# A change to a kernel

A Trainium2 kernel in Tile for eight cores. Each change is traced through the code before it is run; then its result is given, and at the end why.

## The inputs

From the reference program:

~~~python
kernel_name = 'mk_adaln_ffn_d1_seqx_r4_6548fc'
~~~

The reference program's inputs, by name, type and shape, before any split over the cores:

~~~text
x: bfloat16 [2, 1024, 256]
cond_512: bfloat16 [2, 128]
L0_cond_W_dec: bfloat16 [128, 7710]
L0_cond_b_dec: bfloat16 [7710]
L0_cond_V: bfloat16 [30, 256]
L0_ffn_gate_w: bfloat16 [8, 256]
L0_ffn_lb_bias: bfloat16 [8]
L0_ffn_w1: bfloat16 [8, 256, 256]
L0_ffn_w2: bfloat16 [8, 256, 256]
L0_ffn_cfc: bfloat16 [256, 256]
L0_ffn_cproj: bfloat16 [256, 256]
~~~

## The kernel

This version passes the check below.

~~~python
from concourse import bass, mybir
from concourse.kernels.custom_comms.operand import DstId, remote_transfer
from concourse.libnrt import PhysicalAddress, get_dma_mask_from_physical, logical_to_physical_core_id
F32 = mybir.dt.float32
BF = mybir.dt.bfloat16
ALU = mybir.AluOpType
ACTF = mybir.ActivationFunctionType
ENG = mybir.EngineType
N_CORES = 8
ALL = ("core_a", "core_b", "hbm")
def input_shard_spec():
    return {
        "x": ("core_a", ("core_b", "hbm"), None),
        "L0_ffn_w1": (ALL, None, None),
        "L0_ffn_w2": (ALL, None, None),
        "L0_ffn_cfc": (ALL, None),
        "L0_ffn_cproj": (ALL, None),
    }
def _phys(arm, rank):
    return logical_to_physical_core_id(arm.logical - arm.logical % N_CORES + rank, arm.node_id_4 & 1, trn_type="TRN2")
def _engines(arm, src, dst):
    return get_dma_mask_from_physical(_phys(arm, src), _phys(arm, dst))
def _routes(arm, ranks, per):
    me, taken, found = arm.pa.phys, 0, {}
    todo = [(bin(get_dma_mask_from_physical(me, _phys(arm, d))).count("1"), d) for d in ranks]
    for _, d in sorted(todo):
        ph = _phys(arm, d)
        free = get_dma_mask_from_physical(me, ph) & ~taken
        mask = sum(1 << e for e in [e for e in range(16) if free >> e & 1][:per])
        taken |= mask
        pa = PhysicalAddress.from_phys(ph)
        found[d] = (DstId(rid=pa.rid, pnc=pa.pnc), mask)
    return found
def kernel(tc, ins, outs):
    nc = tc.nc
    x, cond, W, bdec, V = ins["x"], ins["cond_512"], ins["L0_cond_W_dec"], ins["L0_cond_b_dec"], ins["L0_cond_V"]
    gw, lb, w1, w2 = ins["L0_ffn_gate_w"], ins["L0_ffn_lb_bias"], ins["L0_ffn_w1"], ins["L0_ffn_w2"]
    cfc, cproj = ins["L0_ffn_cfc"], ins["L0_ffn_cproj"]
    out = outs[0]
    with tc.sbuf_pool(name="sb", bufs=1) as sb, tc.psum_pool(name="ps", bufs=1) as ps:
        def T(shape, name, dt=BF):
            return sb.tile(shape, dt, name=name)
        def P(shape, name, tag, dt=F32):
            return ps.tile(shape, dt, name=name, tag=tag)
        mm, tp = nc.tensor.matmul, nc.tensor.transpose
        vcopy, acopy = nc.vector.tensor_copy, nc.scalar.copy
        Ud = T([128, 2, 32], "Ud", F32)
        Ad = T([128, 2, 256], "Ad")
        Ash = T([32, 256], "Ash")
        wd0 = T([128, 8, 256], "wd0")
        wd1 = T([128, 8, 256], "wd1")
        cpd = T([128, 8, 64], "cpd")
        og = T([128, 2, 8, 256], "og")
        Wt = T([128, 960], "Wt")
        muT = T([128, 2], "muT")
        mown = T([128, 1], "mown")
        V_ = T([30, 256], "V_")
        gwn = T([8, 256], "gwn")
        w1n = T([128, 2, 256], "w1n")
        w2n = T([128, 2, 256], "w2n")
        cpn = T([32, 256], "cpn")
        xn = T([128, 2, 256], "xn")
        cfn = T([32, 256], "cfn")
        Wl = T([128, 32], "Wl")
        bdl = T([128, 32], "bdl")
        bd = T([128, 2, 32], "bd")
        Ut = T([128, 2, 32], "Ut", F32)
        lb17 = T([128, 17], "lb17")
        one = T([128, 1], "one")
        ident = T([128, 128], "ident")
        dz = T([128, 512], "dz")
        Uf = T([128, 8, 32], "Uf", F32)
        Uh = T([128, 2, 32], "Uh")
        Ul = T([128, 2, 32], "Ul")
        e30 = T([128, 32], "e30")
        VT = T([128, 2, 40], "VT")
        sg = T([128, 2, 9], "sg", F32)
        pe = T([128, 2, 8], "pe", F32)
        rd = T([128, 2, 1], "rd", F32)
        with tc.manual_schedule(engines={ENG.SP, ENG.Activation, ENG.Pool, ENG.DVE}):
            nc.vector.memset(dz[:], 0.0)
            nc.vector.memset(ident[:], 0.0)
            nc.vector.memset(bd[:], 0.0)
            nc.vector.memset(Wl[:], 0.0)
            nc.vector.memset(bdl[:], 0.0)
            nc.vector.memset(bdl[0:1, 30:31], 1.0)
            nc.scalar.preload_act_table_set("natural_log_exp_and_others")
            for arm in tc.SwitchCoreId([ENG.SP]):
                r = arm.logical % N_CORES
                nc.sync.dma_start(out=Wt[:], in_=W[:, r * 960:(r + 1) * 960])
            nc.scalar.dma_start(out=muT[:], in_=cond.rearrange("b m -> m b"))
            nc.sync.dma_start(out=xn[:], in_=x[0].rearrange("(t p) d -> p t d", p=128))
            nc.scalar.dma_start(out=V_[:], in_=V[:, :])
            nc.sync.dma_start(out=w2n[:], in_=w2[0].rearrange("(t p) h -> p t h", p=128))
            nc.sync.dma_start(out=w1n[:], in_=w1[0].rearrange("(t p) d -> p t d", p=128))
            for arm in tc.SwitchCoreId([ENG.SP]):
                b = arm.logical % N_CORES // 4
                nc.sync.dma_start(out=mown[:], in_=cond[b:b + 1, :].rearrange("b m -> m b"))
            nc.sync.dma_start(out=cfn[:], in_=cfc[:, :])
            nc.vector.memset(lb17[:], 0.0)
            nc.vector.memset(lb17[0:1, 16:17], 1e30)
            nc.sync.dma_start(out=lb17[0:1, 8:16], in_=lb[:].unsqueeze(0))
            nc.sync.dma_start(out=cpn[:], in_=cproj[:, :])
            nc.gpsimd.dma_start(out=gwn[:], in_=gw[:, :])
            nc.gpsimd.affine_select(out=ident[:], in_=ident[:], pattern=[[-1, 128]], compare_op=ALU.not_equal, fill=1.0, base=0, channel_multiplier=1)
            nc.gpsimd.dma_start(out=bd[:, :, 0:30], in_=bdec[0:7680].rearrange("(p t k) -> p t k", p=128, t=2))
            nc.gpsimd.dma_start(out=Wl[:, 0:30], in_=W[:, 7680:7710])
            nc.gpsimd.dma_start(out=bdl[0:1, 0:30], in_=bdec[7680:7710].unsqueeze(0))
            nc.vector.memset(Uf[:], 0.0)
            nc.vector.memset(e30[:], 0.0)
            nc.vector.memset(e30[0:1, 30:31], 1.0)
            nc.vector.memset(one[:], 1.0)
            nc.vector.memset(VT[:], 0.0)
            nc.vector.memset(sg[:], 1e-6)
        ob = T([128, 2, 256], "ob")
        w1T = T([128, 2, 256], "w1T")
        cT = T([128, 2, 64], "cT")
        As = T([32, 256], "As")
        Ss = T([32, 32], "Ss")
        ws0 = T([128, 256], "ws0")
        ws1 = T([128, 256], "ws1")
        xT = T([128, 2, 256], "xT")
        GT = T([32, 17], "GT", F32)
        z = T([128, 256], "z", F32)
        zb = T([32, 256], "zb")
        top = T([128, 2, 8], "top", F32)
        wt = T([128, 2, 10], "wt", F32)
        lw = T([128, 2, 10], "lw", F32)
        cap = T([128, 2, 9], "cap", F32)
        dg = T([128, 2, 128], "dg")
        sx = T([128, 2, 8, 32], "sx")
        zs = T([128, 2, 256], "zs")
        rsh = T([128, 2, 256], "rsh")
        hsh = T([128, 2, 256], "hsh")
        mu32 = T([128, 2, 16], "mu32")
        with tc.manual_schedule(engines={ENG.PE, ENG.DVE, ENG.Activation, ENG.Pool}):
            serial = iter(range(99))
            def dummy(n, tag, cols=256):
                pd = P([128, 512], f"pd{next(serial)}", tag)
                for _ in range(n):
                    mm(pd[:, 0:cols], lhsT=dz[:, 0:128], rhs=dz[:, 0:cols], start=True, stop=True)
            def turned(dst, src, b):
                for a in range(2):
                    mm(dst[:, a * 128:(a + 1) * 128], lhsT=src[:, a, b], rhs=ident[:], start=True, stop=True)
            halves = slice(0, 128), slice(128, 256)
            dummy(12, "po1")
            vcopy(mu32[:], muT[:].unsqueeze(2).to_broadcast([128, 2, 16]))
            psU = [P([128, 120], f"psU{half}", ("m0", "m1")[half]) for half in range(2)]
            for half, copy in enumerate((vcopy, acopy)):
                for j in range(4):
                    mm(psU[half][32 * j:32 * j + 32], lhsT=mu32[:].rearrange("m b c -> m (b c)"), rhs=Wt[:, 240 * j + 120 * half:240 * j + 120 * half + 120], start=True, stop=True, tile_position=(0, 32 * j))
                copy(Uf[:, 4 * half:4 * half + 4, 0:30], psU[half][:].rearrange("p (i k) -> p i k", k=30))
            for t, copy in enumerate((vcopy, acopy)):
                px = P([128, 256], f"px{t}", ("h0", "h1")[t])
                for a in range(2):
                    mm(px[:, halves[a]], lhsT=xn[:, a, t::2], rhs=ident[:], start=True, stop=True)
                copy(xT[:, t], px[:])
            p20 = P([128, 256], "pw20", "h2")
            turned(p20, w2n, halves[0])
            acopy(ws0[:], p20[:])
            psV = P([128, 2, 40], "psV", "m0", BF)
            for t in range(2):
                tp(psV[:, t, 0:30], V_[:, halves[t]], ident[0:30, 0:30])
                tp(psV[:, t, 32:40], gwn[:, halves[t]], ident[0:8, 0:8])
            vcopy(VT[:, :, 0:30], psV[:, :, 0:30])
            vcopy(VT[:, :, 32:40], psV[:, :, 32:40])
            pw1 = [P([128, 256], f"pw1{b}", ("h3", "h0")[b]) for b in range(2)]
            for b in range(2):
                turned(pw1[b], w1n, halves[b])
                acopy(w1T[:, b], pw1[b][:])
            with tc.collective(replica_groups=[list(range(8))], shared_outs=[Ud[:], Ad[:], Ash[:], wd0[:], wd1[:], cpd[:]], sems=10) as cc:
                i0 = cc.remote_dma_broadcast_einops(
                    Ud[:], Uf[0::4],
                    remote_sem=cc.sems[0], rearrange="R (j s) (p t) k -> s (R j p) t k", sizes={"t": 2, "j": 4})
                cc.wait_inc(cc.sems[0], i0, acquire=[Ud[:]])
                i2 = []
                i2.append(cc.remote_dma_broadcast_einops(wd0[:], ws0[:], remote_sem=cc.sems[5], local_sem=cc.sems[7], repeat="R p f -> S p R f"))
                nc.vector.tensor_tensor(out=Uh[:], in0=Ud[:], in1=bd[:], op=ALU.add)
                nc.gpsimd.tensor_tensor(out=Ut[:], in0=Ud[:], in1=bd[:], op=ALU.add)
                nc.vector.tensor_tensor(out=Ul[:], in0=Ut[:], in1=Uh[:], op=ALU.subtract)
                psZ = [P([128, 128], f"psZ{n}", ("m1", "po0")[n]) for n in range(2)]
                def zpart(u, rhs, **how):
                    for n in range(2):
                        for j in range(4):
                            mm(psZ[n][32 * j:32 * j + 32], lhsT=u, rhs=rhs(n), start=how.get("start", False), stop=how.get("stop", False), tile_position=(0, 32 * j))
                for t in range(2):
                    zpart(Uh[:, t], lambda n: xT[:, t, halves[n]], start=(t == 0))
                zpart(Wl[:], lambda n: mown[:].to_broadcast([128, 128]))
                zpart(bdl[:], lambda n: one[:].to_broadcast([128, 128]))
                for t in range(2):
                    zpart(Ul[:, t], lambda n: xT[:, t, halves[n]], stop=(t == 1))
                vcopy(z[:, 0:128], psZ[0][:])
                psG = P([32, 17], "psG", "m0")
                mm(psG[:], lhsT=e30[:], rhs=lb17[:], start=True, stop=False, skip_group_check=True)
                for t in range(2):
                    mm(psG[:, 0:16], lhsT=VT[:, t, 0:32], rhs=VT[:, t, 32:40].unsqueeze(1).to_broadcast([128, 2, 8]), start=False, stop=(t == 1), skip_group_check=True)
                acopy(GT[:], psG[:])
                acopy(z[:, 128:256], psZ[1][:])
                psA = P([32, 256], "psA", "po1")
                for t in range(2):
                    mm(psA[:], lhsT=VT[:, t, 0:32], rhs=w1T[:, t, :], start=(t == 0), stop=(t == 1))
                acopy(As[:], psA[:])
                p21 = P([128, 256], "pw21", "h0")
                turned(p21, w2n, halves[1])
                vcopy(ws1[:], p21[:])
                psL = [P([128, 17], f"psL{t}", ("h1", "h2")[t]) for t in range(2)]
                for t in range(2):
                    mm(psL[t][:], lhsT=z[0:32, t * 128:(t + 1) * 128], rhs=GT[:], start=True, stop=True)
                    nc.scalar.activation(out=pe[:, t, 0:8], in_=psL[t][:, 0:8], func=ACTF.Exp, scale=-1.0)
                pc = P([128, 2, 2, 32], "pc", "m1")
                for i, own in enumerate((cfn, cpn)):
                    for b in range(2):
                        mm(pc[:, i, b, :], lhsT=own[:, halves[b]], rhs=ident[0:32, 0:32], start=True, stop=True)
                acopy(cT[:], pc[:].rearrange("p i b c -> p i (b c)"))
                po = [P([128, 256], f"po{t}", f"po{t}") for t in range(2)]
                def residual(t):
                    mm(po[t][:], lhsT=ident[:], rhs=xn[:, t, :], start=True, stop=False, skip_group_check=True)
                residual(0)
                residual(1)
                dummy(3, "h3")
                psS = P([32, 32], "psS", "h0")
                for t in range(2):
                    mm(psS[:], lhsT=VT[:, t, 0:32], rhs=cT[:, 0, 32 * t:32 * t + 32], start=(t == 0), stop=(t == 1))
                dummy(5, "h3")
                vts, vstt, vrec = nc.vector.tensor_scalar, nc.vector.scalar_tensor_tensor, nc.vector.reciprocal
                chain = [
                    lambda t: nc.vector.max(out=top[:, t, :], in_=psL[t][:, 8:16]),
                    lambda t: vts(out=cap[:, t, :], in0=psL[t][:, 8:17], scalar1=top[:, t, 1:2], scalar2=1e-30, op0=ALU.is_ge, op1=ALU.max),
                    lambda t: vts(out=pe[:, t, 0:8], in0=pe[:, t, 0:8], scalar1=1e30, scalar2=1.0, op0=ALU.min, op1=ALU.add),
                    lambda t: vrec(out=sg[:, t, 0:8], in_=pe[:, t, 0:8]),
                    lambda t: vstt(out=wt[:, t, 0:9], in0=sg[:, t, :], scalar=1.0, in1=cap[:, t, :], op0=ALU.mult, op1=ALU.min, accum_out=wt[:, t, 9:10]),
                ]
                for i, t in ((2, 0), (0, 0), (3, 0), (1, 0), (2, 1), (0, 1), (4, 0), (3, 1), (1, 1), (4, 1)):
                    chain[i](t)
                experts = slice(0, 4), slice(4, 8)
                def root(t, g):
                    nc.scalar.activation(out=sx[:, t, experts[g], :], in_=lw[:, t, experts[g]].unsqueeze(2).to_broadcast([128, 4, 32]), func=ACTF.Exp, scale=0.5)
                def diagonal(t):
                    vts(out=dg[:, t, :], in0=ident[:], scalar1=rd[:, t, :], scalar2=None, op0=ALU.mult)
                for t in range(2):
                    nc.scalar.activation(out=lw[:, t, :], in_=wt[:, t, :], func=ACTF.Ln)
                    if t == 0:
                        acopy(Ss[:], psS[:])
                    nc.scalar.activation(out=rd[:, t, :], in_=lw[:, t, 9:10], func=ACTF.Exp, scale=-0.5)
                    for g in range(2):
                        root(t, g)
                    if t == 0:
                        diagonal(0)
                for arm in tc.SwitchCoreId([ENG.Pool]):
                    r = arm.logical % N_CORES
                    cc.remote_dma_fused([
                        remote_transfer(dst_ids=[to], dma_engine_mask=mask, remote_sem=cc.sems[1].sem, src=As[:], dst=Ad[32 * (r % 4):32 * (r % 4) + 32, r // 4, :])
                        for to, mask in _routes(arm, range(N_CORES), 2).values()], local_sem=cc.sems[2])
                i2.append(cc.remote_dma_broadcast_einops(wd1[:], ws1[:], remote_sem=cc.sems[6], local_sem=cc.sems[4], repeat="R p f -> S p R f"))
                i3 = cc.remote_dma_broadcast_einops(Ash[:].rearrange("p (r f) -> p r f", r=8), Ss[:], remote_sem=cc.sems[3], local_sem=cc.sems[8], repeat="R p f -> S p R f")
                i4 = cc.remote_dma_broadcast_einops(cpd[:], cT[:, 1], remote_sem=cc.sems[9], repeat="R p f -> S p R f")
                nc.gpsimd.tensor_copy(zb[:], z[0:32, :])
                cc.wait_inc(cc.sems[1], 16, acquire=[Ad[:]])
                cc.wait_inc(cc.sems[3], i3, acquire=[Ash[:]])
                cc.wait_inc(cc.sems[5], i2[0], acquire=[wd0[:]])
                cc.wait_inc(cc.sems[6], i2[1], acquire=[wd1[:]])
                cc.wait_inc(cc.sems[9], i4, acquire=[cpd[:]])
                cc.wait_inc(cc.sems[8], 16, acquire_for_writing=[Ss[:]])
                cc.wait_inc(cc.sems[2], 16, acquire_for_writing=[As[:]])
                cc.wait_inc(cc.sems[4], 16, acquire_for_writing=[ws1[:]])
                cc.wait_inc(cc.sems[7], 16, acquire_for_writing=[ws0[:]])
            def weight(t, gs, tag):
                psB = P([128, len(gs), 128], f"psB{t}{gs[0]}", tag)
                for i, g in enumerate(gs):
                    mm(psB[:, i, :], lhsT=sx[:, t, experts[g], :].rearrange("p j k -> p (j k)"), rhs=dg[:, t, :], start=True, stop=True)
                return psB
            def scale(t, gs, psB):
                nc.vector.tensor_tensor(out=zs[:, gs[0]:gs[0] + len(gs), halves[t]], in0=psB[:], in1=z[:, halves[t]].unsqueeze(1).to_broadcast([128, len(gs), 128]), op=ALU.mult)
            rr, hd = T([128, 2, 4, 2, 2, 128], "rr"), T([128, 2, 4, 2, 2, 128], "hd")
            def layer1(t, gs, tags):
                ph = [P([128, len(gs), 2, 128], f"ph{t}{gs[0]}{j}", tags[j]) for j in range(4)]
                for i, g in enumerate(gs):
                    for h in range(2):
                        for j in range(4):
                            mm(ph[j][:, i, h, :], lhsT=Ad[32 * j:32 * j + 32, g, halves[h]], rhs=zs[32 * j:32 * j + 32, g, halves[t]], start=True, stop=True)
                return [(rr[:, t, j, gs[0]:gs[0] + len(gs)], ph[j], hd[:, t, j, gs[0]:gs[0] + len(gs)]) for j in range(4)]
            def vrelu(u):
                vts(out=u[0], in0=u[1][:], scalar1=0.0, scalar2=None, op0=ALU.max)
            def relu(u):
                nc.scalar.activation(out=u[0], in_=u[1][:], func=ACTF.Relu)
            def square(u, eng=nc.vector):
                eng.tensor_tensor(out=u[2], in0=u[0], in1=u[0], op=ALU.mult)
            def layer2(t, g, j, last=False):
                for h in range(2):
                    mm(po[t][:], lhsT=hd[:, t, j, g, h, :], rhs=(wd0, wd1)[h][:, 4 * g + j, :], start=False, stop=(last and h == 1), skip_group_check=True)
            def shared2(t):
                for h in range(2):
                    mm(po[t][:], lhsT=hsh[:, h, halves[t]], rhs=cpd[:, :, 32 * h:32 * h + 32], start=False, stop=(t == 0 and h == 1), skip_group_check=True)
            pB0, pB1 = weight(0, [0], "m0"), weight(0, [1], "m1")
            dummy(3, "h3")
            scale(0, [0], pB0)
            scale(0, [1], pB1)
            diagonal(1)
            ua = layer1(0, [0], ["h0", "h1", "h2", "h3"])
            pB2 = weight(1, [0, 1], "m0")
            psh = P([128, 2, 256], "psh", "m1")
            for h in range(2):
                mm(psh[:, h, :], lhsT=Ash[:, halves[h]], rhs=zb[:], start=True, stop=True)
            ub = layer1(0, [1], ["h0", "h1", "h2", "m0"])
            relu(ua[0])
            vrelu(ua[1])
            relu(ua[2])
            square(ua[0])
            relu(ua[3])
            scale(1, [0, 1], pB2)
            for j in (1, 2, 3):
                square(ua[j])
            nc.scalar.activation(out=rsh[:], in_=psh[:], func=ACTF.Relu)
            nc.vector.tensor_tensor(out=hsh[:], in0=rsh[:], in1=rsh[:], op=ALU.mult)
            for j in range(4):
                relu(ub[j])
                square(ub[j])
            for j in range(3):
                layer2(0, 0, j)
            uc = layer1(1, [0, 1], ["h3", "m1", "h0", "h1"])
            layer2(0, 0, 3)
            relu(uc[0])
            square(uc[0], nc.gpsimd)
            vrelu(uc[3])
            relu(uc[1])
            relu(uc[2])
            for j in (3, 1, 2):
                square(uc[j])
            shared2(1)
            for j in range(4):
                layer2(0, 1, j)
            shared2(0)
            acopy(ob[:, 0, :], po[0][:])
            for j in (3, 1, 0, 2):
                for g in range(2):
                    layer2(1, g, j, j == 2 and g == 1)
            acopy(ob[:, 1, :], po[1][:])
        pieces = [(0, 0, 128)] + [(1, 0, 48), (1, 48, 96), (1, 96, 128)]
        with tc.collective(replica_groups=[list(range(8))], shared_outs=[og[:]], sems=len(pieces)) as cc:
            for arm in tc.SwitchCoreId([ENG.Pool, ENG.SP]):
                r = arm.logical % N_CORES
                if r:
                    pa = PhysicalAddress.from_phys(_phys(arm, 0))
                    for i, (t, lo, hi) in enumerate(pieces):
                        cc.remote_dma(og[lo:hi, t, r, :], ob[lo:hi, t, :], remote_sem=cc.sems[i], pid=pa.pnc, routing_id=pa.rid, dma_engine_mask=_engines(arm, r, 0))
                else:
                    total = sum(bin(_engines(arm, s, 0)).count("1") for s in range(1, N_CORES))
                    to = out.rearrange("b (r t p) d -> t p (b r) d", r=4, p=128)
                    cc.wait_entry_barrier(synchronizes=[og[:]])
                    with tc.manual_schedule(engines={ENG.SP}):
                        for i, (t, lo, hi) in enumerate(pieces):
                            if lo == 0:
                                nc.sync.dma_start(out=to[t, :, 0, :], in_=ob[:, t, :])
                            cc.wait_inc(cc.sems[i], total, acquire=[og[lo:hi, t]])
                            nc.sync.dma_start(out=to[t, lo:hi, 1:8, :], in_=og[lo:hi, t, 1:8])
~~~

## The check

Each version is built for the chip and then run in the instruction-level simulator with its race detector on. The run must end, and the outputs must be finite and agree with the reference within bounds. A version can fail by a data race, a semaphore race, a deadlock, NaN or inf, wrong values, a read of memory that it has not written, or a refusal by the build. The simulator fills memory that was never written with NaN and refuses most reads of bytes that still belong to an earlier tile. Tile gives a tile its slot at its first write; tiles of one tag take their slots in the order in which the code first writes them, while other ready work may be reordered; a deadlock over slots is found when the kernel is built.

## Change 1, to the kernel above

~~~diff
--- before.py
+++ after.py
@@ -114,7 +114,8 @@
             nc.vector.memset(sg[:], 1e-6)
         ob = T([128, 2, 256], "ob")
         w1T = T([128, 2, 256], "w1T")
-        cT = T([128, 2, 64], "cT")
+        cfT = T([128, 2, 32], "cfT")
+        cpT = T([128, 2, 32], "cpT")
         As = T([32, 256], "As")
         Ss = T([32, 32], "Ss")
         ws0 = T([128, 256], "ws0")
@@ -168,6 +169,9 @@
             for b in range(2):
                 turned(pw1[b], w1n, halves[b])
                 acopy(w1T[:, b], pw1[b][:])
+            pcf = P([128, 2, 32], "pcf", "h1")
+            for b in range(2):
+                mm(pcf[:, b, :], lhsT=cfn[:, halves[b]], rhs=ident[0:32, 0:32], start=True, stop=True)
             with tc.collective(replica_groups=[list(range(8))], shared_outs=[Ud[:], Ad[:], Ash[:], wd0[:], wd1[:], cpd[:]], sems=10) as cc:
                 i0 = cc.remote_dma_broadcast_einops(
                     Ud[:], Uf[0::4],
@@ -176,6 +180,7 @@
                 i2 = []
                 i2.append(cc.remote_dma_broadcast_einops(wd0[:], ws0[:], remote_sem=cc.sems[5], local_sem=cc.sems[7], repeat="R p f -> S p R f"))
                 nc.vector.tensor_tensor(out=Uh[:], in0=Ud[:], in1=bd[:], op=ALU.add)
+                vcopy(cfT[:], pcf[:])
                 nc.gpsimd.tensor_tensor(out=Ut[:], in0=Ud[:], in1=bd[:], op=ALU.add)
                 nc.vector.tensor_tensor(out=Ul[:], in0=Ut[:], in1=Uh[:], op=ALU.subtract)
                 psZ = [P([128, 128], f"psZ{n}", ("m1", "po0")[n]) for n in range(2)]
@@ -200,6 +205,10 @@
                 for t in range(2):
                     mm(psA[:], lhsT=VT[:, t, 0:32], rhs=w1T[:, t, :], start=(t == 0), stop=(t == 1))
                 acopy(As[:], psA[:])
+                psS = P([32, 32], "psS", "h3")
+                for t in range(2):
+                    mm(psS[:], lhsT=VT[:, t, 0:32], rhs=cfT[:, t, :], start=(t == 0), stop=(t == 1))
+                vcopy(Ss[:], psS[:])
                 p21 = P([128, 256], "pw21", "h0")
                 turned(p21, w2n, halves[1])
                 vcopy(ws1[:], p21[:])
@@ -207,21 +216,20 @@
                 for t in range(2):
                     mm(psL[t][:], lhsT=z[0:32, t * 128:(t + 1) * 128], rhs=GT[:], start=True, stop=True)
                     nc.scalar.activation(out=pe[:, t, 0:8], in_=psL[t][:, 0:8], func=ACTF.Exp, scale=-1.0)
-                pc = P([128, 2, 2, 32], "pc", "m1")
-                for i, own in enumerate((cfn, cpn)):
-                    for b in range(2):
-                        mm(pc[:, i, b, :], lhsT=own[:, halves[b]], rhs=ident[0:32, 0:32], start=True, stop=True)
-                acopy(cT[:], pc[:].rearrange("p i b c -> p i (b c)"))
+                pcp = P([128, 2, 32], "pcp", "m1")
+                for b in range(2):
+                    mm(pcp[:, b, :], lhsT=cpn[:, halves[b]], rhs=ident[0:32, 0:32], start=True, stop=True)
+                acopy(cpT[:], pcp[:])
                 po = [P([128, 256], f"po{t}", f"po{t}") for t in range(2)]
                 def residual(t):
                     mm(po[t][:], lhsT=ident[:], rhs=xn[:, t, :], start=True, stop=False, skip_group_check=True)
                 residual(0)
                 residual(1)
-                dummy(3, "h3")
-                psS = P([32, 32], "psS", "h0")
-                for t in range(2):
-                    mm(psS[:], lhsT=VT[:, t, 0:32], rhs=cT[:, 0, 32 * t:32 * t + 32], start=(t == 0), stop=(t == 1))
-                dummy(5, "h3")
+                dummy(4, "m0")
+                psh = [P([128, 256], f"psh{h}", ("h0", "h3")[h]) for h in range(2)]
+                for h in range(2):
+                    mm(psh[h][:], lhsT=Ash[:, halves[h]], rhs=zb[:], start=True, stop=True)
+                dummy(4, "m0")
                 vts, vstt, vrec = nc.vector.tensor_scalar, nc.vector.scalar_tensor_tensor, nc.vector.reciprocal
                 chain = [
                     lambda t: nc.vector.max(out=top[:, t, :], in_=psL[t][:, 8:16]),
@@ -235,26 +243,31 @@
                 experts = slice(0, 4), slice(4, 8)
                 def root(t, g):
                     nc.scalar.activation(out=sx[:, t, experts[g], :], in_=lw[:, t, experts[g]].unsqueeze(2).to_broadcast([128, 4, 32]), func=ACTF.Exp, scale=0.5)
+                def vrelu(u):
+                    vts(out=u[0], in0=u[1][:], scalar1=0.0, scalar2=None, op0=ALU.max)
+                def arelu(u):
+                    nc.scalar.activation(out=u[0], in_=u[1][:], func=ACTF.Relu)
                 def diagonal(t):
                     vts(out=dg[:, t, :], in0=ident[:], scalar1=rd[:, t, :], scalar2=None, op0=ALU.mult)
                 for t in range(2):
                     nc.scalar.activation(out=lw[:, t, :], in_=wt[:, t, :], func=ACTF.Ln)
-                    if t == 0:
-                        acopy(Ss[:], psS[:])
                     nc.scalar.activation(out=rd[:, t, :], in_=lw[:, t, 9:10], func=ACTF.Exp, scale=-0.5)
                     for g in range(2):
                         root(t, g)
                     if t == 0:
                         diagonal(0)
+                        vrelu((rsh[:, 0], psh[0]))
+                        arelu((rsh[:, 1], psh[1]))
                 for arm in tc.SwitchCoreId([ENG.Pool]):
                     r = arm.logical % N_CORES
                     cc.remote_dma_fused([
                         remote_transfer(dst_ids=[to], dma_engine_mask=mask, remote_sem=cc.sems[1].sem, src=As[:], dst=Ad[32 * (r % 4):32 * (r % 4) + 32, r // 4, :])
                         for to, mask in _routes(arm, range(N_CORES), 2).values()], local_sem=cc.sems[2])
+                i3 = cc.remote_dma_broadcast_einops(Ash[:].rearrange("p (r f) -> p r f", r=8), Ss[:], remote_sem=cc.sems[3], local_sem=cc.sems[8], repeat="R p f -> S p R f")
                 i2.append(cc.remote_dma_broadcast_einops(wd1[:], ws1[:], remote_sem=cc.sems[6], local_sem=cc.sems[4], repeat="R p f -> S p R f"))
-                i3 = cc.remote_dma_broadcast_einops(Ash[:].rearrange("p (r f) -> p r f", r=8), Ss[:], remote_sem=cc.sems[3], local_sem=cc.sems[8], repeat="R p f -> S p R f")
-                i4 = cc.remote_dma_broadcast_einops(cpd[:], cT[:, 1], remote_sem=cc.sems[9], repeat="R p f -> S p R f")
                 nc.gpsimd.tensor_copy(zb[:], z[0:32, :])
+                i4 = cc.remote_dma_broadcast_einops(cpd[:], cpT[:].rearrange("p b c -> p (b c)"), remote_sem=cc.sems[9], repeat="R p f -> S p R f")
+                nc.gpsimd.tensor_tensor(out=hsh[:], in0=rsh[:], in1=rsh[:], op=ALU.mult)
                 cc.wait_inc(cc.sems[1], 16, acquire=[Ad[:]])
                 cc.wait_inc(cc.sems[3], i3, acquire=[Ash[:]])
                 cc.wait_inc(cc.sems[5], i2[0], acquire=[wd0[:]])
@@ -279,10 +292,6 @@
                         for j in range(4):
                             mm(ph[j][:, i, h, :], lhsT=Ad[32 * j:32 * j + 32, g, halves[h]], rhs=zs[32 * j:32 * j + 32, g, halves[t]], start=True, stop=True)
                 return [(rr[:, t, j, gs[0]:gs[0] + len(gs)], ph[j], hd[:, t, j, gs[0]:gs[0] + len(gs)]) for j in range(4)]
-            def vrelu(u):
-                vts(out=u[0], in0=u[1][:], scalar1=0.0, scalar2=None, op0=ALU.max)
-            def relu(u):
-                nc.scalar.activation(out=u[0], in_=u[1][:], func=ACTF.Relu)
             def square(u, eng=nc.vector):
                 eng.tensor_tensor(out=u[2], in0=u[0], in1=u[0], op=ALU.mult)
             def layer2(t, g, j, last=False):
@@ -290,46 +299,39 @@
                     mm(po[t][:], lhsT=hd[:, t, j, g, h, :], rhs=(wd0, wd1)[h][:, 4 * g + j, :], start=False, stop=(last and h == 1), skip_group_check=True)
             def shared2(t):
                 for h in range(2):
-                    mm(po[t][:], lhsT=hsh[:, h, halves[t]], rhs=cpd[:, :, 32 * h:32 * h + 32], start=False, stop=(t == 0 and h == 1), skip_group_check=True)
+                    mm(po[t][:], lhsT=hsh[:, h, halves[t]], rhs=cpd[:, :, 32 * h:32 * h + 32], start=False, stop=False, skip_group_check=True)
             pB0, pB1 = weight(0, [0], "m0"), weight(0, [1], "m1")
-            dummy(3, "h3")
+            dummy(3, "h2")
             scale(0, [0], pB0)
+            diagonal(1)
             scale(0, [1], pB1)
-            diagonal(1)
             ua = layer1(0, [0], ["h0", "h1", "h2", "h3"])
             pB2 = weight(1, [0, 1], "m0")
-            psh = P([128, 2, 256], "psh", "m1")
-            for h in range(2):
-                mm(psh[:, h, :], lhsT=Ash[:, halves[h]], rhs=zb[:], start=True, stop=True)
-            ub = layer1(0, [1], ["h0", "h1", "h2", "m0"])
-            relu(ua[0])
-            vrelu(ua[1])
-            relu(ua[2])
-            square(ua[0])
-            relu(ua[3])
             scale(1, [0, 1], pB2)
+            for j in range(4):
+                arelu(ua[j])
+                square(ua[j])
+            shared2(0)
+            ub = layer1(0, [1], ["m1", "h0", "h1", "m0"])
+            for j in range(3):
+                arelu(ub[j])
+            square(ub[0])
+            vrelu(ub[3])
             for j in (1, 2, 3):
-                square(ua[j])
-            nc.scalar.activation(out=rsh[:], in_=psh[:], func=ACTF.Relu)
-            nc.vector.tensor_tensor(out=hsh[:], in0=rsh[:], in1=rsh[:], op=ALU.mult)
+                square(ub[j])
+            shared2(1)
             for j in range(4):
-                relu(ub[j])
-                square(ub[j])
-            for j in range(3):
                 layer2(0, 0, j)
-            uc = layer1(1, [0, 1], ["h3", "m1", "h0", "h1"])
-            layer2(0, 0, 3)
-            relu(uc[0])
+            uc = layer1(1, [0, 1], ["h2", "h3", "m1", "h0"])
+            arelu(uc[0])
             square(uc[0], nc.gpsimd)
             vrelu(uc[3])
-            relu(uc[1])
-            relu(uc[2])
+            arelu(uc[1])
+            arelu(uc[2])
             for j in (3, 1, 2):
                 square(uc[j])
-            shared2(1)
             for j in range(4):
-                layer2(0, 1, j)
-            shared2(0)
+                layer2(0, 1, j, j == 3)
             acopy(ob[:, 0, :], po[0][:])
             for j in (3, 1, 0, 2):
                 for g in range(2):
~~~

### Trace

**Step 1. The hunks in order.**
- Tiles: `cT` [128,2,64] is split into `cfT` and `cpT`, each [128,2,32] BF.
- Before the collective: two matmuls write `pcf` (tag h1) from `cfn`.
- Inside the collective: `vcopy(cfT[:], pcf[:])` goes on DVE. `psS` moves from h0 to h3, directly after `psA`, and DVE copies it to `Ss`.
- `pc` becomes `pcp` (tag m1), holding only the `cpn` half, and ACT copies it to `cpT`.
- Dummies move from h3 to m0. `psh` becomes two tiles, h0 and h3, and its matmuls `lhsT=Ash[:, halves[h]], rhs=zb[:]` move up between the dummies.
- `vrelu` and `arelu` are defined earlier, and the relus of `psh` into `rsh` run at t == 0.
- On Pool, the `Ss` broadcast moves before the `wd1` one, `zb` is copied before `i4`, and `hsh` is computed on Pool. All of this precedes the wait_incs.
- Tail: `shared2` moves earlier with `stop=False`; layer 2 of t = 0 stops at j == 3. Tags of `ub`, `uc` are redistributed.

**Step 2. `pcf` and `cfT`.** Tag h1 last held `px1`, read by `copy(xT[:, t], px[:])` on ACT before `pcf` is written. `pcf[:, b, :]` is 128 partitions by 32 columns, with K = 32 from `cfn[:, halves[b]]`. The two matmuls use disjoint columns and nothing accumulates. The copy to `cfT` precedes the `psS` matmuls. The next h1 tile, `psL0`, is written after that copy. This closes.

**Step 3. `psS` on h3.** The previous h3 tile is `pw1[0]`, read by `acopy(w1T[:, b], pw1[b][:])`. `psS` is [32,32], accumulated over t = 0 (start) and t = 1 (stop). The index changes from `cT[:, 0, 32*t:32*t+32]` to `cfT[:, t, :]`, the same data because the old rearrange put b outermost. `vcopy(Ss[:], psS[:])` frees h3 before `psh[1]`, and `Ss` is written before `i3` reads it.

**Step 4. `pcp` and `cpT`.** m1 last held `psZ0`, which `vcopy(z[:, 0:128], psZ[0][:])` empties. `cpT[:].rearrange("p b c -> p (b c)")` gives [128,64], matching the old `cT[:, 1]` and the 64 columns of each `cpd` slot. The layout agrees.

**Step 5. Who writes `zb` before the moved matmul reads it?** The moved lines are `mm(psh[h][:], lhsT=Ash[:, halves[h]], rhs=zb[:], start=True, stop=True)`. A search for writes of `zb` gives exactly one: `nc.gpsimd.tensor_copy(zb[:], z[0:32, :])`. In the new text that line stands well below, after the Pool remote DMAs. Previously `psh` stood after the whole collective, so the copy preceded the read.

Both trips, h = 0 (bank h0) and h = 1 (bank h3), read all of `zb`, 32 partitions by 256, with no earlier write. Tile tracks dependencies from the access history as traced, so the read has no producer, and the later copy is ordered after the read as write-after-read. Since a tile takes its slot at its first write, `zb` has no written slot when the matmul is traced. The suspicion stands.

**Step 6. Does `Ash` fare better?** It is the other operand of the same matmul. Its bytes arrive through `i3 = cc.remote_dma_broadcast_einops(Ash[:].rearrange(...), Ss[:], remote_sem=cc.sems[3], ...)`, issued lower down. Its arrival is made visible by `cc.wait_inc(cc.sems[3], i3, acquire=[Ash[:]])`, lower still. There is no earlier write or acquire of `Ash`; membership in `shared_outs` brings no data.

For h = 0 columns 0:128, and for h = 1 columns 128:256, are read before this core has sent `Ss`. A peer's broadcast might land during the read, which would be a race as well. The Trainium skill's DMA engines page says that data is known to have landed only once the full completion increment has arrived; here the matmul has no such wait before it.

**Step 7. Does the stale read flow on?** `vrelu((rsh[:, 0], psh[0]))` and `arelu((rsh[:, 1], psh[1]))` consume the result. Pool then forms `hsh` from `rsh`, also before the waits, and `shared2` adds it into `po`. Nothing recomputes `psh` after the acquire. The shared expert's contribution therefore depends wholly on the unwritten operands.

**Step 8. Could it be a wait cycle instead?** The Pool copy of `zb` must follow the `psh` reads. `psh[0]` needs h0 free of `pw21` (`vcopy(ws1[:], p21[:])`), and `psh[1]` needs h3 free of `psS`. Neither depends on Pool work below. If the build waited for `zb` to receive a slot before placing its reader, while the writer waits for the reader, a cycle would result; the printed lines do not show which treatment is used.

**Step 9. Other PSUM tags.** Dummies on m0 follow `psG`, drained by `acopy(GT[:], psG[:])`. `dummy(3, "h2")` needs `psL1` drained, and the chain entries plus the `pe` Exp read it earlier. `ua` on h0 and h3 needs `psh` drained by the relus above. `ub` takes m1 after `pB1` was read by `scale(0, [1], pB1)`, h0 and h1 after `arelu(ua[0])` and `arelu(ua[1])`, and m0 after `scale(1, [0, 1], pB2)`. `uc` takes h2 and h3 after `ua[2]`, `ua[3]`, then m1 and h0 after `ub[0]`, `ub[1]`. These all close.

**Step 10. Operands and flags.** `hsh` on Pool reads and writes SBUF only, so the GpSimd ban on PSUM is not touched. `vrelu` on `psh[0]` has a single PSUM tensor input. `po[t]` still starts with `residual(t)` and every later matmul has start=False. For t = 0 the final one is `layer2(0, 1, 3, True)`, for t = 1 it is j == 2, g == 1. Sums do not depend on the moved order beyond rounding.

**Step 11. Weighing.** The fault met first is the `psh` matmul: `zb` has no write before its read on any schedule, and `Ash` has neither write nor acquire. This is certain. A slot cycle depends on the builder. The forecast is a refused read of memory never written, with a build-time deadlock next in likelihood.

Verdict before the run: it reads memory that it has not written, or goes out of bounds (chance of passing: 4 in 100).

### Result

The version read memory that it had not written, or went out of bounds.

~~~text
concourse.bass_interp.WorkerFailure: Worker process crashed during simulation: 1 (exit code 1), 2 (exit code 1), 3 (exit code 1), 4 (exit code 1), 5 (exit code 1), 6 (exit code 1), 7 (exit code 1), 8 (exit code 1)
Worker 1 raised RuntimeError: Attempt to read data for sbuf tensor Ash_102 (id: 8) accessed memory that's uninitialized
(The other workers' errors are in this exception's `raised`, and on stderr.)
~~~

## Trying a fix

Step 6 found this fault: the message's uninitialized `Ash_102`, reported by Worker 1, is the moved `psh` operand, read before `i3` and its acquire; step 5's `zb` read is the same slip. The matmuls and their consumers must follow both producers, before `ua` reuses h0 and h3.

~~~diff
--- before.py
+++ after.py
@@ -227,7 +227,4 @@
                 residual(1)
                 dummy(4, "m0")
-                psh = [P([128, 256], f"psh{h}", ("h0", "h3")[h]) for h in range(2)]
-                for h in range(2):
-                    mm(psh[h][:], lhsT=Ash[:, halves[h]], rhs=zb[:], start=True, stop=True)
                 dummy(4, "m0")
                 vts, vstt, vrec = nc.vector.tensor_scalar, nc.vector.scalar_tensor_tensor, nc.vector.reciprocal
@@ -257,6 +254,4 @@
                     if t == 0:
                         diagonal(0)
-                        vrelu((rsh[:, 0], psh[0]))
-                        arelu((rsh[:, 1], psh[1]))
                 for arm in tc.SwitchCoreId([ENG.Pool]):
                     r = arm.logical % N_CORES
@@ -268,5 +263,4 @@
                 nc.gpsimd.tensor_copy(zb[:], z[0:32, :])
                 i4 = cc.remote_dma_broadcast_einops(cpd[:], cpT[:].rearrange("p b c -> p (b c)"), remote_sem=cc.sems[9], repeat="R p f -> S p R f")
-                nc.gpsimd.tensor_tensor(out=hsh[:], in0=rsh[:], in1=rsh[:], op=ALU.mult)
                 cc.wait_inc(cc.sems[1], 16, acquire=[Ad[:]])
                 cc.wait_inc(cc.sems[3], i3, acquire=[Ash[:]])
@@ -306,4 +300,10 @@
             diagonal(1)
             scale(0, [1], pB1)
+            psh = [P([128, 256], f"psh{h}", ("h0", "h3")[h]) for h in range(2)]
+            for h in range(2):
+                mm(psh[h][:], lhsT=Ash[:, halves[h]], rhs=zb[:], start=True, stop=True)
+            vrelu((rsh[:, 0], psh[0]))
+            arelu((rsh[:, 1], psh[1]))
+            nc.gpsimd.tensor_tensor(out=hsh[:], in0=rsh[:], in1=rsh[:], op=ALU.mult)
             ua = layer1(0, [0], ["h0", "h1", "h2", "h3"])
             pB2 = weight(1, [0, 1], "m0")
~~~

`Ash` is now read after its acquire and `zb` after its copy, while every Pool send precedes the Pool square of `rsh`, so no core withholds data another needs. Banks h0 and h3 are free after `ws1` and `Ss` are copied, and both relus drain them before `ua`. `hsh` is written before either `shared2`. The remaining risk is a fault in the early `Ss` path or the new bank order that the crash hid; the recount finds none. Chance of passing: 88 in 100.

The patched version passed the check.

The run confirms the patch: it cures the fault for `Ash`, which the message names, and for `zb`, whose fault is read from the code alone; no chip ran it. It gives up the early `psh`. The two banks, the DVE/ACT split and Pool's `hsh` stay. Raising `i3`, its wait and the `zb` copy above the place that change 1 gave `psh` should be another mend. "every Pool send precedes the Pool square" holds only in the first collective; the `og` sends follow it.

## Why change 1 failed

The rule is how `wait_inc` itself works: as used here it holds no engine, and this core's later accesses to its `acquire=` buffers wait for the count. A read placed before it gets no wait. Before the change `psh` stood after the collective, so the acquire and the `zb` copy both preceded it.

On a chip the product could be wrong: the DMA engines page says data has landed only at the full increment, and no wait for it stands before the `psh` matmuls of change 1.

The trace in hindsight. The forecast was right. Step 6 decided it for the operand that the message names, and step 5 found the same fault in `zb`; both findings hold. Step 5 is loose in placing the `zb` copy after the Pool remote DMAs: the `cpd` send, `i4`, still follows that copy, which does not alter the fault. Step 8 left a cycle over the slot of `zb` open; the result settles it, because the build finished and simulation began. The race in step 6 with peers' arrivals was not reported; the patched version orders the read after `i3`'s count. It also writes `zb` first. Its pass bears out the tag orders of steps 2 to 4 and, for the tail, of step 9, with `psh` now between `pB1` and `ua`.

To carry over. When a matmul on a broadcast's destination is moved up, check that the broadcast, its `wait_inc` with that buffer in `acquire=`, and the local writer of the other operand all still precede it in the code.
